# A change to a kernel

A Trainium2 kernel in raw Bass. Each change is traced through the code before it is run; then its result is given, and at the end why.

## The kernel

This version passes the check below. Parts that the changes do not touch are left out, as marked.

~~~python
from contextlib import ExitStack
import concourse.bass as bass
from concourse import mybir
F32 = mybir.dt.float32
F16 = mybir.dt.float16
I32 = mybir.dt.int32
ALU = mybir.AluOpType
ACT = mybir.ActivationFunctionType
AX = mybir.AxisListType
P = 128
SCALE = 16.0
NEG = -3.0e38
PAD = 8
ROWS_AT = (8, 9, 10, 11)
TILE_AT = (2, 34)
G_AT, U_AT = (0, 8), (4, 12)
SILU_AT, MUL_AT = (4, 5, 12, 13), (8, 9, 16, 17)
HI_AT, LO_AT = (10, 11, 18, 19), (11, 12, 19, 20)
DOWN_AT = (16, 17, 18, 19, 22, 23, 24, 25)
SHIFT_AT, Y_AT = 22, 27
TURN_X_AT, X_OUT_AT = (61, 29), (62, 30)
TAKE_AT = (61, 29)
BURST_AT = range(22, 28)
XW_AT = ((3, 5, 7, 25, 45, 49), (4, 22, 24, 46, 48, 56))
UPDATE_AT = (26, 27, 28, 29, 30, 31, 32, 33, 34, 35, 36, 37, 39, 40, 41, 42, 43, 45, 47, 50, 51, 52)
FIRST = 4
def build(nc, xT, x, h0T, wx, wh, bias, gateT, w_all, tok0, out):
    B, T, D = x.shape
    H = wh.shape[0]
    E = gateT.shape[2]
    KC = H // P
    TOK = B * T
    STEPS = P // B
    NBLK = T // STEPS
    PAIRS = NBLK // 2
    WIN = 2 * STEPS
    WCOL = w_all.shape[2]
    INNER = WCOL // (3 * KC)
    HALF = INNER // 2
    IC = INNER // P
    HC = IC // 2
    QC = IC // 4 * P
    GU = KC * 2 * INNER
    CHUNK = 512
    NCH = E * WCOL // CHUNK
    RING = 4
    REGION = TOK + P
    ROW = 2 * H
    ROWP = H + PAD
    WINDOW = 2 * E
    FQ = 2 * (NBLK - FIRST)
    LEAST = FQ + 4
    QMAX = FQ + 2 * TOK // P + E - 1
    NQ = QMAX + 2 * WINDOW
    RT = 21
    UP = len(UPDATE_AT)
    UP_FROM = 2
    assert KC == 2 and B == 2 and HALF == 512 and 2 * NCH <= 3 * STEPS and FIRST % 2 == 0
    rows_dram = nc.dram_tensor("expert_rows", (E * REGION + WINDOW * P, ROWP), F32, kind="Internal").ap()
    acc = nc.dram_tensor("accumulated", (TOK + P, H), F32, kind="Internal").ap()
    w_cols = w_all.rearrange("p e c -> p (e c)")
    with ExitStack() as ctx:
        def sb(name, shape, dt):
            return ctx.enter_context(nc.sbuf_tensor(name, shape, dt))
        def ps(name, shape, dt):
            return ctx.enter_context(nc.psum_tensor(name, shape, dt))
        def sem(name):
            return ctx.enter_context(nc.semaphore(name))
        w_hi = sb("w_hi", [P, E, WCOL], F16)
        w_lo = sb("w_lo", [P, E, WCOL], F16)
        w_hi_cols = w_hi[:].rearrange("p e c -> p (e c)")
        w_lo_cols = w_lo[:].rearrange("p e c -> p (e c)")
        ident32 = sb("ident32", [P, P], F32)
        ident16 = sb("ident16", [P, P], F16)
        tri = sb("tri", [P, P], F16)
        all1 = sb("all1", [P, P], F16)
        wx_sb = sb("wx_sb", [P, 2, H], F32)
        wh_hi = sb("wh_hi", [P, 2, H], F16)
# ... lines 79 to 106 left out
        small = sb("small", [1, 448], F32)
        cut, at = {}, 0
        for name, n in dict(cmp=P, cnt=E, full=E, new=E, upto=E, step=E, had=E + 1, place=1, floor=1, qi=1, left=1,
                            ej=WINDOW, sj=WINDOW, gj=WINDOW, irow=WINDOW, qrow=NBLK, frow=NBLK, tri8=E * E).items():
            cut[name] = small[0:1, at:at + n]
            at += n
        cmp, cnt, full, new, upto, step_e, had, place, floor, qi, left, ej, sj, gj, irow, qrow, frow, tri8 = cut.values()
        qi, left = qi.bitcast(I32), left.bitcast(I32)
# ... lines 115 to 117 left out
        xrow_meta = xrow[:, H:H + 2]
        x_T = sb("x_T", [P, 2 * KC, P], F16)
        meta_in = sb("meta_in", [P, 2], F32)
        place_now = sb("place_now", [P, 1], I32)
        weight_now = sb("weight_now", [P, 1], F32)
        y_sb = sb("y_sb", [P, H], F32)
        arena = sb("arena", [P, 2 * INNER], F32)
        hid = arena[:, 0:INNER]
        hT_hi = arena[:, INNER:INNER + INNER // 2].bitcast(F16)
        hT_lo = arena[:, INNER + INNER // 2:2 * INNER].bitcast(F16)
        stage = arena[:].rearrange("p (a c) -> p a c", a=RING)
        wh_sb = stage[:, 0, :].rearrange("p (k n) -> p k n", k=2)
        gate_sb = stage[:, 1, 0:2 * E].rearrange("p (k e) -> p k e", k=2)
        bank = [ps(f"bank{n}", [P, 512], F32) for n in range(8)]
        xw = bank[0:2]
        h32 = bank[2]
        p_y = bank[6]
        misc = bank[7]
        p_x = misc[:, 0:ROW // 2].bitcast(F16)
        p_rows = p_x
        p_lg = misc[:, 0:E]
        p_rank = misc[:, 256:256 + E]
        p_cnt = misc[:, 320:320 + E]
        BETWEEN = dict(g=(bank[3], bank[3]), u=(bank[4], bank[4]))
        AFTER = dict(g=(bank[3], bank[0]), u=(bank[4], bank[1]))
        spare = bank[5]
        s_w = sem("weights_in")
        s_x = [sem("x_in0"), sem("x_in1")]
        s_st = [sem(f"stage_in{n}") for n in range(RING)]
        s_c = sem("consts_vector")
        s_cp = sem("consts_pool")
        s_padc = sem("pad_made")
        s_prep = sem("weights_split")
        s_xw = sem("xw_done")
        s_clr = sem("xw_cleared")
# ... lines 153 to 166 left out
        s_fill = sem("padded")
        s_acc = sem("accumulator_started")
        s_xrow = sem("tile_in")
        s_xtp = sem("tile_turned")
        s_xt = sem("tile_T")
        s_g = sem("gate_done")
        s_u = sem("up_done")
        s_sil = sem("silu_done")
        s_hid = sem("hidden_done")
        s_hhi = sem("hT_hi_done")
        s_hlo = sem("hT_lo_done")
        s_d = sem("down_done")
        s_mt = sem("meta_moved")
        s_y = sem("y_ready")
        s_scat = sem("y_added")
        s_scat_last = sem("y_added_last")
        s_out = sem("out_written")
        block = ctx.enter_context(nc.Block())
        def preact(i, t):
            c = i * P + (t // 2) * 4
            return xw[t % 2][:, c:c + 4]
        def is0(v):
            return isinstance(v, int) and v == 0
        def entry(eng, which, q):
            a = queue[0:1, which, q:q + 1] if isinstance(q, int) else queue[0:1, which, bass.ds(q, 1)]
            return eng.value_load(a, min_val=0, max_val=(E - 1, E * REGION + (WINDOW - 1) * P)[which])
        def tiles_left(eng):
            return eng.value_load(left, min_val=0, max_val=QMAX - LEAST)
        def split_of(blk, tt):
            n = blk * STEPS + tt - 4 if isinstance(blk, int) else -1
            return n if 0 <= n < 2 * NCH else None
        def half_stage(n):
            return stage[:, n // 2 % RING, (n % 2) * CHUNK // 2:(n % 2 + 1) * CHUNK // 2]
        def modes(pr, i):
            blk = pr * 2 + i if isinstance(pr, int) else None
            return dict(routes=blk != 0, tiles=blk is None or blk >= FIRST, ahead=blk is None or blk >= FIRST - 1,
                        last=blk == NBLK - 1)
        def tiles_last(eng):
            eng.wait_ge(s_up, UP * (NBLK - UP_FROM + 1) + 1)
            return tiles_left(eng)
        @block.sync
        def _(sp):
# ... lines 209 to 216 left out
            def load_x(blk, i):
                sp.wait_ge(s_xw, blk + 1)
                sp.dma_start(xt[:, i], xT[:, :, bass.ds((blk + 2) * P, P)]).then_inc(s_x[i], 16)
            def load_tile(q):
                if not is0(q):
                    sp.wait_ge(s_xtp, q)
                    sp.wait_ge(s_mt, 3 * q - 2)
                row = entry(sp, 1, q)
                sp.dma_start(xrow[:], rows_dram[bass.ds(row, P), :]).then_inc(s_xrow, 16)
            def load_tile_a(blk):
                sp.wait_ge(s_up, UP * (blk - UP_FROM + 1))
                sp.wait_ge(s_sc, scattered)
                sp.reg_add(scattered, scattered, 32)
                load_tile(2 * (blk + 1 - FIRST))
# ... lines 231 to 258 left out
            for e in range(E):
                n = sp.value_load(counts_i[0:1, e:e + 1], min_val=0, max_val=TOK)
                sp.dma_start(rows_dram[bass.ds(n + e * REGION, P), :], pad[:]).then_inc(s_fill, 16)
            sp.wait_ge(s_fill, 16 * E)
            sp.wait_ge(s_sc, 32 * NBLK)
# ... lines 264 to 271 left out
        def _(pe):
            def xw_mm(i, p, q, start=False):
                m, k = q // 3, q % 3
                dst = xw[p][:, i * P:(i + 1) * P].rearrange("p (t c b) -> p t c b", c=2, b=B)[:, :, m, :]
                flags = dict(start=start, stop=False, skip_group_check=True)
                if k == 0:
                    return pe.matmul(dst, b_sb[0:1, m * P:(m + 1) * P], ones[0:1, :], **flags)
                mv = xt[:, i, k - 1, :].rearrange("p (t a b) -> p t a b", a=2, b=B)[:, :, p, :]
                return pe.matmul(dst, wx_sb[:, k - 1, m * P:(m + 1) * P], mv, **flags)
            def next_xw(blk, i, tt):
                for p in range(2):
                    if tt in XW_AT[p]:
                        q = XW_AT[p].index(tt)
                        if tt == min(XW_AT[0] + XW_AT[1]):
                            pe.wait_ge(s_x[1 - i], 16 * ((blk + 1) // 2 + 1) if isinstance(blk, int) else
                                       (blk - i) * 8 + 16 * (1 + i))
                        mm = xw_mm(1 - i, p, q)
                        if tt == max(XW_AT[0] + XW_AT[1]):
                            mm.then_inc(s_xw, 1)
            def route(i, gi, tt):
                if tt == 1:
                    n = 0
                    for k in range(2):
                        for hp, gp in ((hi, gate_hi), (hi, gate_lo), (lo, gate_hi)):
                            mm = pe.matmul(p_lg, hp[:, i, k, :], gp[:, k, :], start=(n == 0), stop=(n == 5))
                            n += 1
                    mm.then_inc(s_lg, 1)
                if tt in (4, 6):
                    pe.wait_ge(s_rt, gi * RT + 1)
                    src = hi if tt == 4 else lo
                    for k in range(2):
                        c = (0 if tt == 4 else H) + k * P
                        mm = pe.transpose(p_rows[:, c:c + P], src[:, i, k, :], ident16[:])
                    mm.then_inc(s_tr, 1)
                if tt == 14:
                    pe.wait_ge(s_rows, gi * 4 + 4)
                    pe.wait_ge(s_rt, gi * RT + 13)
                    pe.matmul(p_rank, tri[:], chosen[:], start=True, stop=False)
                    pe.matmul(p_rank, all1[:], seen[:, i, :], start=False, stop=True)
                    pe.matmul(p_cnt, all1[:], seen[:, 1 - i, :], start=False, stop=True,
                              skip_group_check=True).then_inc(s_rk, 1)
            def turn_x(q):
                pe.wait_ge(s_xrow, 16 * (q + 1))
                for c in range(2 * KC):
                    mm = pe.transpose(p_x[:, c * P:(c + 1) * P], xrow16[:, c * P:(c + 1) * P], ident16[:])
                mm.then_inc(s_xtp, 1)
            def gate_up(e, up, c, banks):
                h, a = c // HC, up * INNER + c * P
                dst = banks["u" if up else "g"][h][:, (c % HC) * P:(c % HC + 1) * P]
                n = 0
                for k in range(KC):
                    for w, xpart in ((w_hi, k), (w_hi, KC + k), (w_lo, k)):
                        lhs = w[:, bass.ds(e, 1), k * 2 * INNER + a:k * 2 * INNER + a + P]
                        mm = pe.matmul(dst, lhs.rearrange("p a c -> p (a c)"), x_T[:, xpart, :],
                                       start=(n == 0), stop=(n == 3 * KC - 1), skip_group_check=True)
                        n += 1
                if c % HC == HC - 1:
                    mm.then_inc(s_u if up else s_g, 1)
            def down(e, q, c):
                if c % HC == 0:
                    pe.wait_ge(s_hlo, 4 * q + 6 + 2 * (c // HC))
                for n, (hp, w) in enumerate(((hT_hi, w_hi), (hT_hi, w_lo), (hT_lo, w_hi))):
                    rhs = w[:, bass.ds(e, 1), GU + c * H:GU + (c + 1) * H].rearrange("p a c -> p (a c)")
                    mm = pe.matmul(p_y[:, 0:H], hp[:, c * P:(c + 1) * P], rhs, start=(c == 0 and n == 0),
                                   stop=(c == IC - 1 and n == 2))
                if c == IC - 1:
                    mm.then_inc(s_d, 1)
            def keep_warm(n):
                while n > 0:
                    pe.matmul(spare[:, 0:min(n, 4) * P], wh_hi[:, 0, 0:P], w_hi_cols[:, 0:min(n, 4) * P],
                              start=True, stop=True, skip_group_check=True)
                    n -= 4
            experts = {}
            def tile(blk, a, tt):
                q = 2 * (blk - FIRST) + a
                busy = False
                for up in range(2):
                    at = (G_AT, U_AT)[up]
                    for h in range(2):
                        if tt == at[h]:
                            if h == 0 and not up:
                                pe.wait_ge(s_xt, 2 * q + 2)
                                experts[a] = entry(pe, 0, q)
                            pe.wait_ge(s_hid if up else s_sil, 4 * q + 2 * h + 1)
                        if at[h] <= tt < at[h] + HC:
                            gate_up(experts[a], up, HC * h + tt - at[h], BETWEEN)
                            busy = True
                if tt in DOWN_AT:
                    down(experts[a], q, DOWN_AT.index(tt))
                    busy = True
                return busy
            def step(blk, i, tt, routes, tiles, ahead, last):
                t = i * STEPS + tt
                n = blk * STEPS + tt
                pi, pt = (i, tt - 1) if tt else (1 - i, STEPS - 1)
                if tt in (2, 3):
                    pe.wait_ge(s_clr, 2 * blk + tt - 1)
                pe.wait_ge(s_hi, n + 1)
                for w in (wh_hi, wh_lo):
                    for m in range(2):
                        for k in range(2):
                            pe.matmul(preact(i, tt)[:, B * m:B * m + B], w[:, k, m * P:(m + 1) * P],
                                      hi[:, pi, k, B * pt:B * pt + B], start=False, stop=False, skip_group_check=True)
                pe.wait_ge(s_lo, n + 1)
                for m in range(2):
                    for k in range(2):
                        mm = pe.matmul(preact(i, tt)[:, B * m:B * m + B], wh_hi[:, k, m * P:(m + 1) * P],
                                       lo[:, pi, k, B * pt:B * pt + B], start=False, stop=False, skip_group_check=True)
                mm.then_inc(s_pre, 1)
                if not last:
                    next_xw(blk, i, tt)
                if routes:
                    if tt == 1 and tiles:
                        pe.wait_ge(s_xt, 4 * (blk - FIRST) + 2)
                    route(1 - i, blk - 1, tt)
                if tiles:
                    a = tile(blk, 0, tt - TILE_AT[0])
                    b = tile(blk, 1, tt - TILE_AT[1])
                    if tt in BURST_AT:
                        keep_warm(5 if a or b else 9)
                    elif not (a or b) and tt != 1:
                        keep_warm(6)
                    if tt == TURN_X_AT[1]:
                        pe.wait_ge(s_up, UP * (blk - UP_FROM) + 1)
                        turn_x(2 * (blk - FIRST) + 1)
                if ahead and tt == TURN_X_AT[0]:
                    if not tiles:
                        pe.wait_ge(s_up, UP * (blk - UP_FROM) + 1)
                    turn_x(2 * (blk + 1 - FIRST))
                if ahead and not tiles and tt >= STEPS - 8:
                    keep_warm(9)
            def pair(pr):
                for i in range(2):
                    for tt in range(STEPS):
                        step(pr * 2 + i, i, tt, **modes(pr, i))
# ... lines 407 to 410 left out
            for p in range(2):
                for q in range(6):
                    mm = xw_mm(0, p, q, start=(q == 0))
            mm.then_inc(s_xw, 1)
            pair(0)
            pair(1)
            with pe.Fori(FIRST // 2, PAIRS - 1) as pr:
                pair(pr)
            pair(PAIRS - 1)
            def all_gate_up(q, halves=(0, 1)):
                if 0 in halves:
                    experts[0] = entry(pe, 0, q)
                    pe.wait_ge(s_xt, 2 * q + 2)
                    pe.wait_ge(s_hid, 4 * q + 1)
                for h in halves:
                    for up in range(2):
                        for c in range(HC):
                            gate_up(experts[0], up, h * HC + c, AFTER)
            def all_down(q, turn=None):
                e = entry(pe, 0, q)
                for c in range(IC):
                    if c == HC and turn is not None:
                        turn_x(turn)
                    down(e, q, c)
            pe.wait_ge(s_hi, T + 1)
            pe.wait_ge(s_lo, T + 1)
            pe.wait_ge(s_xt, 2 * FQ + 2)
            route(1, NBLK - 1, 1)
            all_gate_up(FQ, (0,))
            route(1, NBLK - 1, 4)
            route(1, NBLK - 1, 6)
            all_gate_up(FQ, (1,))
            route(1, NBLK - 1, 14)
            pe.wait_ge(s_up, UP * (NBLK - UP_FROM) + 1)
            turn_x(FQ + 1)
            all_down(FQ)
            all_gate_up(FQ + 1)
            m = tiles_last(pe)
            turn_x(FQ + 2)
            with pe.Fori(FQ + 2, m + LEAST - 1) as q:
                all_gate_up(q)
                all_down(q - 1, q + 1)
            all_gate_up(m + LEAST - 1)
            all_down(m + LEAST - 2)
            all_down(m + LEAST - 1)
        @block.scalar
        def _(act):
            def route(gi, tt):
                if tt in ROWS_AT:
                    n = ROWS_AT.index(tt)
                    act.wait_ge(s_tr, gi * 2 + 2)
                    if n == 0 and not is0(gi):
                        act.wait_ge(s_sc, gi * 32)
                    cols = slice((n % 2) * H, (n % 2 + 1) * H)
                    act.copy(rows16[:, n // 2, cols], p_rows[:, cols]).then_inc(s_rows, 1)
                if tt == 12:
                    act.wait_ge(s_rt, gi * RT + 10)
                    act.activation(st[:, 6:7], st[:, 5:6], ACT.Tanh, scale=0.5 / SCALE).then_inc(s_tanh, 1)
            def x_out(q, parts=(0, 1)):
                for n in parts:
                    act.wait_ge(s_xtp, q + 1)
                    act.copy(x_T[:, KC * n:KC * (n + 1), :].rearrange("p c t -> p (c t)"),
                             p_x[:, KC * n * P:KC * (n + 1) * P]).then_inc(s_xt, 1)
            def silu(q, j, banks):
                if j % 2 == 0:
                    act.wait_ge(s_g, 2 * q + 1 + j // 2)
                act.wait_ge(s_hlo, 4 * q + j + 1)
                act.activation(hid[:, j * QC:(j + 1) * QC], banks["g"][j // 2][:, (j % 2) * QC:(j % 2 + 1) * QC],
                               ACT.Silu, scale=1 / SCALE).then_inc(s_sil, 1)
            def hidden_hi(q, j):
                act.wait_ge(s_hid, 4 * q + j + 2)
                act.copy(hT_hi[:, j * QC:(j + 1) * QC], hid[:, j * QC:(j + 1) * QC]).then_inc(s_hhi, 1)
            def weigh(q):
                act.wait_ge(s_d, q + 1)
                act.wait_ge(s_mt, 3 * q + 3)
                act.activation(y_sb[:], p_y[:, 0:H], ACT.Copy, scale=weight_now[:, 0:1]).then_inc(s_y, 1)
            def tile(blk, a, tt):
                q = 2 * (blk - FIRST) + a
                if tt in SILU_AT:
                    silu(q, SILU_AT.index(tt), BETWEEN)
                if tt in HI_AT:
                    hidden_hi(q, HI_AT.index(tt))
                if tt == Y_AT:
                    weigh(q)
            def split(n):
                c, cols = n // 2, slice(n * CHUNK // 2, (n + 1) * CHUNK // 2)
                act.wait_ge(s_st[c % RING], 16 * (c // RING + 1))
                act.activation(w_hi_cols[:, cols], half_stage(n), ACT.Copy, scale=SCALE).then_inc(s_ch, 1)
            def step(blk, i, tt, routes, tiles, ahead, last):
                n = blk * STEPS + tt
                act.wait_ge(s_pre, n + 1)
                src = preact(i, tt).rearrange("p (c b) -> p c b", c=2)
                act.activation(hi[:, i, :, B * tt:B * tt + B], src, ACT.Tanh, scale=1 / SCALE).then_inc(s_hi, 1)
                act.activation(h32[:, 4 * (tt % 2):4 * (tt % 2) + 4], preact(i, tt), ACT.Tanh,
                               scale=1 / SCALE).then_inc(s_h32, 1)
                if routes:
                    route(blk - 1, tt)
                if tiles:
                    tile(blk, 0, tt - TILE_AT[0])
                    tile(blk, 1, tt - TILE_AT[1])
                    if 0 <= tt - X_OUT_AT[1] < 2:
                        x_out(2 * (blk - FIRST) + 1, (tt - X_OUT_AT[1],))
                if ahead and 0 <= tt - X_OUT_AT[0] < 2:
                    x_out(2 * (blk + 1 - FIRST), (tt - X_OUT_AT[0],))
                if split_of(blk, tt) is not None:
                    split(split_of(blk, tt))
            def pair(pr):
                for i in range(2):
                    for tt in range(STEPS):
                        step(pr * 2 + i, i, tt, **modes(pr, i))
            act.wait_ge(s_w, 96)
            act.activation(st[:, 7:8], h0[:, 0, 0:1], ACT.Silu).then_inc(s_sil, 1)
            act.copy(hi[:, 1, :, P - B:P], h0[:]).then_inc(s_hi, 1)
            pair(0)
            pair(1)
            with act.Fori(FIRST // 2, PAIRS - 1) as pr:
                pair(pr)
            pair(PAIRS - 1)
            def all_silu(q):
                for j in range(4):
                    silu(q, j, AFTER)
            def all_hi(q):
                for j in range(4):
                    hidden_hi(q, j)
            for tt in ROWS_AT:
                route(NBLK - 1, tt)
            route(NBLK - 1, 12)
            all_silu(FQ)
            all_hi(FQ)
            x_out(FQ + 1)
            weigh(FQ)
            all_silu(FQ + 1)
            m = tiles_last(act)
            x_out(FQ + 2)
            all_hi(FQ + 1)
            with act.Fori(FQ + 2, m + LEAST - 1) as q:
                all_silu(q)
                x_out(q + 1)
                weigh(q - 1)
                all_hi(q)
            all_silu(m + LEAST - 1)
            weigh(m + LEAST - 2)
            all_hi(m + LEAST - 1)
            weigh(m + LEAST - 1)
        @block.vector
        def _(v):
            def route(i, gi, tt):
                def done(k):
                    v.wait_ge(s_rt, gi * RT + k)
                def op(o):
                    o.then_inc(s_rt, 1)
# ... lines 562 to 588 left out
                if tt == 10:
                    done(8)
                    op(v.tensor_reduce(st[:, 4:5], pick[:], AX.X, ALU.max))
                    op(v.tensor_tensor(st[:, 5:6], st[:, 0:1], st[:, 1:2], ALU.subtract))
                if tt == 11:
                    done(10)
# ... lines 595 to 623 left out
            def update(n, k, flush=False):
                if k == 15:
                    regs["at"] = v.value_load(qi, min_val=0, max_val=QMAX)
                if k:
                    v.wait_ge(s_up, UP * n + k + (1 if flush else 0))
                j3 = cmp[:, 0:WINDOW * E].rearrange("p (j e) -> p j e", e=E)
                q3 = cmp[:, 0:E * NBLK].rearrange("p (e q) -> p e q", e=E)
                e3 = cmp[:, 0:E * E].rearrange("p (e q) -> p e q", e=E)
                def each(a):
                    return a.unsqueeze(1).to_broadcast([1, WINDOW, E])
# ... lines 634 to 640 left out
                elif k == 3:
                    o = v.tensor_tensor(new, full, had[:, 0:E], ALU.subtract)
                elif k == 4:
                    o = v.tensor_tensor(e3, tri8, new.unsqueeze(1).to_broadcast([1, E, E]), ALU.mult)
# ... lines 645 to 650 left out
                elif k == 8:
                    o = v.tensor_tensor(step_e, had[:, 1:E + 1], had[:, 0:E], ALU.subtract)
                elif k == 9:
                    o = v.tensor_tensor(step_e, step_e, new, ALU.subtract)
                elif k == 10:
                    o = v.tensor_tensor(j3, j3, each(step_e), ALU.mult)
# ... lines 657 to 665 left out
                elif k == 15:
                    o = v.tensor_scalar(queue[0:1, 0, bass.ds(regs["at"], WINDOW)], ej, float(E - 1), None, ALU.min)
                elif k == 16:
                    o = v.tensor_copy(queue[0:1, 1, bass.ds(regs["at"], WINDOW)], gj)
                elif k == 17:
                    o = v.tensor_copy(had[:, 0:E], full)
# ... lines 672 to 676 left out
                elif k == 20:
                    o = v.tensor_copy(qi, place)
                else:
                    o = v.tensor_scalar(left, place, -float(LEAST), 0.0, ALU.add, ALU.max)
                o.then_inc(s_up, 1)
            regs = {}
            def times_up(q, j, banks):
                v.wait_ge(s_sil, 4 * q + 2 + j)
                v.wait_ge(s_u, 2 * q + 1 + j // 2)
                part = hid[:, j * QC:(j + 1) * QC]
                v.scalar_tensor_tensor(out=part, in0=banks["u"][j // 2][:, (j % 2) * QC:(j % 2 + 1) * QC],
                                       scalar=1 / SCALE, in1=part, op0=ALU.mult, op1=ALU.mult).then_inc(s_hid, 1)
            def hidden_lo(q, j):
                v.wait_ge(s_hhi, 4 * q + j + 1)
                cols = slice(j * QC, (j + 1) * QC)
                v.tensor_tensor(hT_lo[:, cols], hid[:, cols], hT_hi[:, cols], ALU.subtract).then_inc(s_hlo, 1)
            def take(q):
                v.wait_ge(s_xrow, 16 * (q + 1))
                if not is0(q):
                    v.wait_ge(s_mt, 3 * q)
                v.tensor_copy(meta_in[:], xrow_meta).then_inc(s_mt, 1)
            def shift(q):
                v.wait_ge(s_mt, 3 * q + 1)
                if not is0(q):
                    v.wait_ge(s_scat, 16 * q)
                v.tensor_copy(place_now[:], meta_in[:, 0:1]).then_inc(s_mt, 1)
                v.tensor_copy(weight_now[:], meta_in[:, 1:2]).then_inc(s_mt, 1)
            def tile(blk, a, tt):
                q = 2 * (blk - FIRST) + a
                if tt in MUL_AT:
                    times_up(q, MUL_AT.index(tt), BETWEEN)
                if tt in LO_AT:
                    hidden_lo(q, LO_AT.index(tt))
                if tt == SHIFT_AT:
                    shift(q)
            def split(n):
                v.wait_ge(s_ch, n + 1)
                cols = slice(n * CHUNK // 2, (n + 1) * CHUNK // 2)
                v.scalar_tensor_tensor(out=w_lo_cols[:, cols], in0=half_stage(n), scalar=SCALE,
                                       in1=w_hi_cols[:, cols], op0=ALU.mult, op1=ALU.subtract).then_inc(s_cl, 1)
            def step(blk, i, tt, routes, tiles, ahead, last):
                n = blk * STEPS + tt
                v.wait_ge(s_h32, n + 1)
                v.tensor_tensor(lo[:, i, :, B * tt:B * tt + B],
                                h32[:, 4 * (tt % 2):4 * (tt % 2) + 4].rearrange("p (c b) -> p c b", c=2),
                                hi[:, i, :, B * tt:B * tt + B], ALU.subtract).then_inc(s_lo, 1)
                if tt < 2:
                    v.memset(xw[tt % 2][:, (1 - i) * P:(2 - i) * P], 0.0).then_inc(s_clr, 1)
                if routes:
                    route(1 - i, blk - 1, tt)
                    if not isinstance(blk, int) or blk >= UP_FROM:
                        if tt == 16:
                            update(blk - UP_FROM, 0)
                        if tt in UPDATE_AT[1:]:
                            update(blk - UP_FROM, UPDATE_AT.index(tt))
                if tiles:
                    tile(blk, 0, tt - TILE_AT[0])
                    tile(blk, 1, tt - TILE_AT[1])
                    if tt == TAKE_AT[1]:
                        take(2 * (blk - FIRST) + 1)
                if ahead and tt == TAKE_AT[0]:
                    take(2 * (blk + 1 - FIRST))
                if split_of(blk, tt) is not None:
                    split(split_of(blk, tt))
            def pair(pr):
                for i in range(2):
                    for tt in range(STEPS):
                        step(pr * 2 + i, i, tt, **modes(pr, i))
# ... lines 745 to 749 left out
            v.memset(place, 0.0)
            v.memset(qi.bitcast(F32), 0.0).then_inc(s_hlo, 4)
            v.memset(floor, -2.0).then_inc(s_hid, 1)
            v.wait_ge(s_w, 96)
            v.tensor_scalar(wh_hi[:], wh_sb, SCALE, None, ALU.mult).then_inc(s_prep, 1)
            v.tensor_scalar(gate_hi[:], gate_sb, SCALE, None, ALU.mult).then_inc(s_prep, 1)
            v.tensor_scalar(wx_sb[:], wx_sb[:], SCALE, None, ALU.mult).then_inc(s_prep, 1)
            v.tensor_scalar(b_sb[:], b_sb[:], SCALE, None, ALU.mult).then_inc(s_prep, 1)
            v.wait_ge(s_prep, 4)
            v.scalar_tensor_tensor(out=wh_lo[:], in0=wh_sb, scalar=SCALE, in1=wh_hi[:],
                                   op0=ALU.mult, op1=ALU.subtract).then_inc(s_prep, 1)
            v.scalar_tensor_tensor(out=gate_lo[:], in0=gate_sb, scalar=SCALE, in1=gate_hi[:],
                                   op0=ALU.mult, op1=ALU.subtract).then_inc(s_prep, 1)
            v.wait_ge(s_hi, 1)
            v.tensor_tensor(lo[:, 1, :, P - B:P], h0[:], hi[:, 1, :, P - B:P], ALU.subtract).then_inc(s_lo, 1)
            v.wait_ge(s_cp, 5)
            v.wait_ge(s_padc, 3)
            v.wait_ge(s_hid, 1)
            pair(0)
            pair(1)
            with v.Fori(FIRST // 2, PAIRS - 1) as pr:
                pair(pr)
            pair(PAIRS - 1)
            def all_times_up(q):
                for j in range(4):
                    times_up(q, j, AFTER)
            def all_lo(q):
                for j in range(4):
                    hidden_lo(q, j)
            for tt in range(2, 14):
                route(1, NBLK - 1, tt)
            all_times_up(FQ)
            for tt in range(15, 20):
                route(1, NBLK - 1, tt)
            last = NBLK - UP_FROM
            update(last, 0)
            v.wait_ge(s_up, UP * last + 1)
            v.tensor_copy(counts_i[:], cnt).then_inc(s_up, 1)
# ... lines 788 to 790 left out
            for k in range(1, UP):
                update(last, k, flush=True)
            all_times_up(FQ + 1)
            m = tiles_last(v)
            all_lo(FQ + 1)
            shift(FQ + 1)
            take(FQ + 2)
            with v.Fori(FQ + 2, m + LEAST - 1) as q:
                all_times_up(q)
                all_lo(q)
                shift(q)
                take(q + 1)
            all_times_up(m + LEAST - 1)
            all_lo(m + LEAST - 1)
            shift(m + LEAST - 1)
        @block.gpsimd
        def _(pool):
            def iota(out, pattern, base_, mult=0):
                return pool.iota(out, pattern, base=base_, channel_multiplier=mult,
                                 allow_small_or_imprecise_dtypes=True)
            pool.memset(ident32[:], 0.0).then_inc(s_cp, 1)
            pool.memset(tri[:], 1.0).then_inc(s_cp, 1)
            pool.memset(tri8, 1.0).then_inc(s_padc, 1)
            pool.memset(pad[:], 0.0).then_inc(s_padc, 1)
            pool.wait_ge(s_cp, 2)
            pool.affine_select(out=ident32[:], in_=ident32[:], compare_op=ALU.not_equal, fill=1.0, base=0,
                               pattern=[[-1, P]], channel_multiplier=1).then_inc(s_cp, 1)
            pool.affine_select(out=tri[:], in_=tri[:], compare_op=ALU.is_gt, fill=0.0, base=0,
                               pattern=[[1, P]], channel_multiplier=-1)
            iota(rev[:], [[-1, E]], E)
            iota(base[:], [[REGION, E]], 0).then_inc(s_cp, 1)
            pool.wait_ge(s_cp, 4)
            pool.tensor_copy(ident16[:], ident32[:]).then_inc(s_cp, 1)
            pool.wait_ge(s_padc, 2)
            pool.affine_select(out=tri8, in_=tri8, compare_op=ALU.is_ge, fill=0.0, base=0,
                               pattern=[[1, E], [-1, E]], channel_multiplier=0)
            iota(irow, [[1, WINDOW]], 0)
            iota(qrow, [[P, NBLK]], P)
            iota(frow, [[P, NBLK]], 1)
            iota(pad[:, H:H + 1], [[0, 1]], TOK, 1).then_inc(s_padc, 1)
            routed = pool.alloc_register("routed_count")
            ready = pool.alloc_register("ready_count")
            pool.reg_mov(routed, RT)
            pool.reg_mov(ready, 1)
            def scatter_rows():
                pool.wait_ge(s_cp, 5)
                pool.wait_ge(s_rt, routed)
                for k in range(2):
                    pool.indirect_dma_start(rows_dram, bass.IndirectOffsetOnAxis(ap=slot[:, k:k + 1], axis=0),
                                            rows[:, k, :], None).then_inc(s_sc, 16)
                pool.reg_add(routed, routed, RT)
            def add_results(s=s_scat):
                pool.wait_ge(s_acc, 16 * (2 + WINDOW))
                pool.wait_ge(s_y, ready)
                pool.indirect_dma_start(acc, bass.IndirectOffsetOnAxis(ap=place_now[:, 0:1], axis=0),
                                        y_sb[:], None, compute_op=ALU.add).then_inc(s, 16)
                pool.reg_add(ready, ready, 1)
            for _ in range(FIRST - 1):
                scatter_rows()
            with pool.Fori(FIRST, NBLK):
                scatter_rows()
                add_results()
                add_results()
            scatter_rows()
            add_results()
            add_results()
            m = tiles_last(pool)
            with pool.Fori(FQ + 2, m + LEAST - 1):
                add_results()
            add_results(s_scat_last)
def kernel(x, cond_1024, L0_cond_Wx, L0_cond_Wh, L0_cond_b, L0_ffn_gate_w, L0_ffn_wg, L0_ffn_wu, L0_ffn_wd):
# ... lines 862 to 869 left out
    def chunks(m):
        return np.ascontiguousarray(m.reshape(kc, P, *m.shape[1:]).swapaxes(0, 1))
# ... lines 872 to 887 left out
    args = [nc.dram_tensor(k, v.shape, mybir.dt.from_np(v.dtype), kind="ExternalInput").ap() for k, v in arrays.items()]
    out = nc.dram_tensor("out", x.shape, F32, kind="ExternalOutput").ap()
# ... lines 890 to 893 left out
~~~

## The check

Each version is built for the chip and then run in the instruction-level simulator with its race detector on. The run must end, and the outputs must be finite and agree with the reference within bounds. A version can fail by a data race, a semaphore race, a deadlock, NaN or inf, wrong values, a read of memory that it has not written, or a refusal by the build. The simulator fills memory that was never written with NaN and refuses most reads of bytes that still belong to an earlier tile. The race detector takes semaphore waits and drains, with what follows from them, as order. Queue order serves between TensorE's matmuls and transposes, except in the row-tile case below; on another engine it does not order a compute instruction's write after an earlier compute instruction's read, whatever the distance. It also counts as data races, when nothing orders them, two engines on one PSUM bank and 32-partition quadrant, reads included; two matmuls from different row tiles of one tiling mode into one bank and quadrant; and two Pool instructions in which different Q7 cores both read or both write the same 16 partitions, the cores being counted from each operand's start partition. A wait on an engine's compute instruction covers its earlier compute instructions. Most reads of SBUF or PSUM bytes last written under another tensor's name are refused, padding included.

## Change 1, to the kernel above

~~~diff
--- before.py
+++ after.py
@@ -11,17 +11,18 @@
 SCALE = 16.0
 NEG = -3.0e38
 PAD = 8
-ROWS_AT = (8, 9, 10, 11)
+ROWS_AT = (7, 8, 9, 10)
 TILE_AT = (2, 34)
-G_AT, U_AT = (0, 8), (4, 12)
-SILU_AT, MUL_AT = (4, 5, 12, 13), (8, 9, 16, 17)
-HI_AT, LO_AT = (10, 11, 18, 19), (11, 12, 19, 20)
-DOWN_AT = (16, 17, 18, 19, 22, 23, 24, 25)
-SHIFT_AT, Y_AT = 22, 27
-TURN_X_AT, X_OUT_AT = (61, 29), (62, 30)
-TAKE_AT = (61, 29)
-BURST_AT = range(22, 28)
-XW_AT = ((3, 5, 7, 25, 45, 49), (4, 22, 24, 46, 48, 56))
+G_AT, U_AT = (0, 6), (3, 9)
+SILU_AT, MUL_AT = (3, 4, 9, 10), (6, 7, 12, 13)
+TURN_AT = (12, 13, 18, 19)
+HI_AT, LO_AT = (14, 15, 20, 21), (15, 16, 21, 22)
+DOWN_AT = (20, 21, 22, 23, 24, 25, 26, 27)
+SHIFT_AT, Y_AT = 24, 28
+TURN_X_AT, X_OUT_AT = (60, 28), ((61, 63), (29, 31))
+TAKE_AT = (60, 28)
+BURST_AT = range(8, 14)
+XW_AT = ((17, 19, 31, 33, 49, 51), (16, 18, 30, 32, 48, 50))
 UPDATE_AT = (26, 27, 28, 29, 30, 31, 32, 33, 34, 35, 36, 37, 39, 40, 41, 42, 43, 45, 47, 50, 51, 52)
 FIRST = 4
 def build(nc, xT, x, h0T, wx, wh, bias, gateT, w_all, tok0, out):
@@ -138,9 +139,8 @@
         p_lg = misc[:, 0:E]
         p_rank = misc[:, 256:256 + E]
         p_cnt = misc[:, 320:320 + E]
-        BETWEEN = dict(g=(bank[3], bank[3]), u=(bank[4], bank[4]))
-        AFTER = dict(g=(bank[3], bank[0]), u=(bank[4], bank[1]))
-        spare = bank[5]
+        BETWEEN = dict(g=(bank[3], bank[3]), u=(bank[4], bank[4]), h=(bank[5], bank[5]))
+        AFTER = dict(g=(bank[3], bank[0]), u=(bank[4], bank[1]), h=(bank[5], bank[2]))
         s_w = sem("weights_in")
         s_x = [sem("x_in0"), sem("x_in1")]
         s_st = [sem(f"stage_in{n}") for n in range(RING)]
@@ -173,6 +173,7 @@
         s_u = sem("up_done")
         s_sil = sem("silu_done")
         s_hid = sem("hidden_done")
+        s_th = sem("hidden_turned")
         s_hhi = sem("hT_hi_done")
         s_hlo = sem("hT_lo_done")
         s_d = sem("down_done")
@@ -315,18 +316,27 @@
                 for c in range(2 * KC):
                     mm = pe.transpose(p_x[:, c * P:(c + 1) * P], xrow16[:, c * P:(c + 1) * P], ident16[:])
                 mm.then_inc(s_xtp, 1)
-            def gate_up(e, up, c, banks):
-                h, a = c // HC, up * INNER + c * P
-                dst = banks["u" if up else "g"][h][:, (c % HC) * P:(c % HC + 1) * P]
-                n = 0
-                for k in range(KC):
-                    for w, xpart in ((w_hi, k), (w_hi, KC + k), (w_lo, k)):
-                        lhs = w[:, bass.ds(e, 1), k * 2 * INNER + a:k * 2 * INNER + a + P]
-                        mm = pe.matmul(dst, lhs.rearrange("p a c -> p (a c)"), x_T[:, xpart, :],
-                                       start=(n == 0), stop=(n == 3 * KC - 1), skip_group_check=True)
-                        n += 1
-                if c % HC == HC - 1:
+            def gate_up(e, up, h, banks, n0, n1):
+                prods = [(xpart, w, k) for k in range(KC) for xpart, w in ((k, w_hi), (KC + k, w_hi), (k, w_lo))]
+                dst = banks["u" if up else "g"][h]
+                for n in range(n0, n1):
+                    xpart, w, k = prods[n]
+                    a = k * 2 * INNER + up * INNER + h * HALF
+                    rhs = w[:, bass.ds(e, 1), a:a + HALF].rearrange("p a c -> p (a c)")
+                    mm = pe.matmul(dst[:], x_T[:, xpart, :], rhs, start=(n == 0), stop=(n == 3 * KC - 1),
+                                   skip_group_check=True)
+                if n1 == 3 * KC:
                     mm.then_inc(s_u if up else s_g, 1)
+            def turn_hidden(q, j, banks):
+                pe.wait_ge(s_hid, 4 * q + j + 2)
+                h, half = j // 2, banks["h"][j // 2]
+                if j % 2 == 0:
+                    pe.wait_ge(s_hlo, 4 * q + 2 * h + (4 if banks is BETWEEN else 2))
+                for n in range(HC // 2):
+                    a = (j % 2) * QC + n * P
+                    mm = pe.transpose(half[:, a:a + P], hid[:, j * QC + n * P:j * QC + (n + 1) * P], ident32[:])
+                if j % 2:
+                    mm.then_inc(s_th, 1)
             def down(e, q, c):
                 if c % HC == 0:
                     pe.wait_ge(s_hlo, 4 * q + 6 + 2 * (c // HC))
@@ -338,7 +348,7 @@
                     mm.then_inc(s_d, 1)
             def keep_warm(n):
                 while n > 0:
-                    pe.matmul(spare[:, 0:min(n, 4) * P], wh_hi[:, 0, 0:P], w_hi_cols[:, 0:min(n, 4) * P],
+                    pe.matmul(bank[3][:, 0:min(n, 4) * P], wh_hi[:, 0, 0:P], w_hi_cols[:, 0:min(n, 4) * P],
                               start=True, stop=True, skip_group_check=True)
                     n -= 4
             experts = {}
@@ -346,16 +356,21 @@
                 q = 2 * (blk - FIRST) + a
                 busy = False
                 for up in range(2):
-                    at = (G_AT, U_AT)[up]
                     for h in range(2):
-                        if tt == at[h]:
+                        at = (G_AT, U_AT)[up][h]
+                        if tt == at:
                             if h == 0 and not up:
                                 pe.wait_ge(s_xt, 2 * q + 2)
                                 experts[a] = entry(pe, 0, q)
                             pe.wait_ge(s_hid if up else s_sil, 4 * q + 2 * h + 1)
-                        if at[h] <= tt < at[h] + HC:
-                            gate_up(experts[a], up, HC * h + tt - at[h], BETWEEN)
+                        if at <= tt < at + 3:
+                            gate_up(experts[a], up, h, BETWEEN, 2 * (tt - at), 2 * (tt - at) + 2)
                             busy = True
+                if tt in TURN_AT:
+                    turn_hidden(q, TURN_AT.index(tt), BETWEEN)
+                    busy = True
+                    if tt == TURN_AT[1]:
+                        pe.wait_ge(s_sil, 4 * q + 5)
                 if tt in DOWN_AT:
                     down(experts[a], q, DOWN_AT.index(tt))
                     busy = True
@@ -388,9 +403,9 @@
                     a = tile(blk, 0, tt - TILE_AT[0])
                     b = tile(blk, 1, tt - TILE_AT[1])
                     if tt in BURST_AT:
-                        keep_warm(5 if a or b else 9)
+                        pass
                     elif not (a or b) and tt != 1:
-                        keep_warm(6)
+                        keep_warm(4 if tt in XW_AT[0] + XW_AT[1] else 6)
                     if tt == TURN_X_AT[1]:
                         pe.wait_ge(s_up, UP * (blk - UP_FROM) + 1)
                         turn_x(2 * (blk - FIRST) + 1)
@@ -424,8 +439,10 @@
                     pe.wait_ge(s_hid, 4 * q + 1)
                 for h in halves:
                     for up in range(2):
-                        for c in range(HC):
-                            gate_up(experts[0], up, h * HC + c, AFTER)
+                        gate_up(experts[0], up, h, AFTER, 0, 3 * KC)
+            def all_turn(q):
+                for j in range(4):
+                    turn_hidden(q, j, AFTER)
             def all_down(q, turn=None):
                 e = entry(pe, 0, q)
                 for c in range(IC):
@@ -443,15 +460,19 @@
             route(1, NBLK - 1, 14)
             pe.wait_ge(s_up, UP * (NBLK - UP_FROM) + 1)
             turn_x(FQ + 1)
+            all_turn(FQ)
+            all_gate_up(FQ + 1)
             all_down(FQ)
-            all_gate_up(FQ + 1)
+            all_turn(FQ + 1)
             m = tiles_last(pe)
             turn_x(FQ + 2)
             with pe.Fori(FQ + 2, m + LEAST - 1) as q:
                 all_gate_up(q)
                 all_down(q - 1, q + 1)
+                all_turn(q)
             all_gate_up(m + LEAST - 1)
             all_down(m + LEAST - 2)
+            all_turn(m + LEAST - 1)
             all_down(m + LEAST - 1)
         @block.scalar
         def _(act):
@@ -474,12 +495,12 @@
             def silu(q, j, banks):
                 if j % 2 == 0:
                     act.wait_ge(s_g, 2 * q + 1 + j // 2)
-                act.wait_ge(s_hlo, 4 * q + j + 1)
                 act.activation(hid[:, j * QC:(j + 1) * QC], banks["g"][j // 2][:, (j % 2) * QC:(j % 2 + 1) * QC],
                                ACT.Silu, scale=1 / SCALE).then_inc(s_sil, 1)
-            def hidden_hi(q, j):
-                act.wait_ge(s_hid, 4 * q + j + 2)
-                act.copy(hT_hi[:, j * QC:(j + 1) * QC], hid[:, j * QC:(j + 1) * QC]).then_inc(s_hhi, 1)
+            def hidden_hi(q, j, banks):
+                act.wait_ge(s_th, 2 * q + 1 + j // 2)
+                act.copy(hT_hi[:, j * QC:(j + 1) * QC],
+                         banks["h"][j // 2][:, (j % 2) * QC:(j % 2 + 1) * QC]).then_inc(s_hhi, 1)
             def weigh(q):
                 act.wait_ge(s_d, q + 1)
                 act.wait_ge(s_mt, 3 * q + 3)
@@ -489,7 +510,7 @@
                 if tt in SILU_AT:
                     silu(q, SILU_AT.index(tt), BETWEEN)
                 if tt in HI_AT:
-                    hidden_hi(q, HI_AT.index(tt))
+                    hidden_hi(q, HI_AT.index(tt), BETWEEN)
                 if tt == Y_AT:
                     weigh(q)
             def split(n):
@@ -508,10 +529,10 @@
                 if tiles:
                     tile(blk, 0, tt - TILE_AT[0])
                     tile(blk, 1, tt - TILE_AT[1])
-                    if 0 <= tt - X_OUT_AT[1] < 2:
-                        x_out(2 * (blk - FIRST) + 1, (tt - X_OUT_AT[1],))
-                if ahead and 0 <= tt - X_OUT_AT[0] < 2:
-                    x_out(2 * (blk + 1 - FIRST), (tt - X_OUT_AT[0],))
+                    if tt in X_OUT_AT[1]:
+                        x_out(2 * (blk - FIRST) + 1, (X_OUT_AT[1].index(tt),))
+                if ahead and tt in X_OUT_AT[0]:
+                    x_out(2 * (blk + 1 - FIRST), (X_OUT_AT[0].index(tt),))
                 if split_of(blk, tt) is not None:
                     split(split_of(blk, tt))
             def pair(pr):
@@ -531,15 +552,15 @@
                     silu(q, j, AFTER)
             def all_hi(q):
                 for j in range(4):
-                    hidden_hi(q, j)
+                    hidden_hi(q, j, AFTER)
             for tt in ROWS_AT:
                 route(NBLK - 1, tt)
             route(NBLK - 1, 12)
             all_silu(FQ)
+            x_out(FQ + 1)
             all_hi(FQ)
-            x_out(FQ + 1)
+            all_silu(FQ + 1)
             weigh(FQ)
-            all_silu(FQ + 1)
             m = tiles_last(act)
             x_out(FQ + 2)
             all_hi(FQ + 1)
@@ -686,10 +707,11 @@
                 part = hid[:, j * QC:(j + 1) * QC]
                 v.scalar_tensor_tensor(out=part, in0=banks["u"][j // 2][:, (j % 2) * QC:(j % 2 + 1) * QC],
                                        scalar=1 / SCALE, in1=part, op0=ALU.mult, op1=ALU.mult).then_inc(s_hid, 1)
-            def hidden_lo(q, j):
+            def hidden_lo(q, j, banks):
                 v.wait_ge(s_hhi, 4 * q + j + 1)
                 cols = slice(j * QC, (j + 1) * QC)
-                v.tensor_tensor(hT_lo[:, cols], hid[:, cols], hT_hi[:, cols], ALU.subtract).then_inc(s_hlo, 1)
+                v.tensor_tensor(hT_lo[:, cols], banks["h"][j // 2][:, (j % 2) * QC:(j % 2 + 1) * QC],
+                                hT_hi[:, cols], ALU.subtract).then_inc(s_hlo, 1)
             def take(q):
                 v.wait_ge(s_xrow, 16 * (q + 1))
                 if not is0(q):
@@ -706,7 +728,7 @@
                 if tt in MUL_AT:
                     times_up(q, MUL_AT.index(tt), BETWEEN)
                 if tt in LO_AT:
-                    hidden_lo(q, LO_AT.index(tt))
+                    hidden_lo(q, LO_AT.index(tt), BETWEEN)
                 if tt == SHIFT_AT:
                     shift(q)
             def split(n):
@@ -775,7 +797,7 @@
                     times_up(q, j, AFTER)
             def all_lo(q):
                 for j in range(4):
-                    hidden_lo(q, j)
+                    hidden_lo(q, j, AFTER)
             for tt in range(2, 14):
                 route(1, NBLK - 1, tt)
             all_times_up(FQ)
~~~

### Trace

1. Hunks in order.
- Constants: `ROWS_AT` moves one step earlier. The gate, up, silu, mul, hi, lo, down, shift and weigh steps are retimed. `TURN_AT` is new; `TURN_X_AT`, `X_OUT_AT`, `TAKE_AT`, `BURST_AT` and `XW_AT` move.
- Banks: `spare` goes; `h` is banks 5/5 in `BETWEEN` and 5/2 in `AFTER`.
- New semaphore `s_th`.
- `gate_up` swaps operands (`x_T` stationary, 512 weight columns moving). New `turn_hidden` transposes `hid` in fp32 into the `h` bank.
- `keep_warm` writes `bank[3]`.
- PE `tile`: two matmuls a step, the turns, a wait on `s_sil`.
- PE `step`: warm-up counts.
- PE tail: `all_turn` added, order changed.
- ScalarE `silu` loses its `s_hlo` wait; `hidden_hi` reads the `h` bank after `s_th`.
- ScalarE `x_out` steps and tail order.
- VectorE `hidden_lo` reads the `h` bank instead of `hid`.

2. Numbers. `B == 2` gives STEPS = 64; `KC == 2` gives H = 256; `HALF == 512` gives INNER = 1024, IC = 8, HC = 4, QC = 256. `s_sil` and `s_hid` start at 1, `s_hlo` at 4. After part j of tile q: `s_sil` = `s_hid` = 4q+j+2, `s_hhi` = 4q+j+1, `s_hlo` = 4q+j+5. After half h, `s_th` = 2q+h+1. Tile time 0 is step 2 for a = 0 and step 34 for a = 1. The first tile is q = 0 in block 4.

3. Operands. `pe.matmul(dst[:], x_T[:, xpart, :], rhs)` is [128,128] against [128,512] and fills one bank with tokens on partitions. The last slice, k = 1, up = 1, h = 1, is columns 3584..4095, below GU = 4096. The transposes take fp32 `hid` and `ident32` into an fp32 bank, dtype unchanged. Pool finishes `ident32` before copying `ident16` from it; the PE's opening waits are left out. ScalarE and VectorE may read PSUM, and `hidden_lo` has one PSUM input. No ground for a refusal appears.

4. Banks 3 and 4, q = 0. Gate half 0 runs at tile times 0–2 and raises `s_g` to 1; silu reads at 3 and 4. Gate half 1 at time 6 waits `s_sil` ≥ 3, which is silu part 1. Up half 0 runs at 3–5, `times_up` reads at 6 and 7, and up half 1 at 9 waits `s_hid` ≥ 3. For q = 1, gate half 0 waits `s_sil` ≥ 5 and up half 0 waits `s_hid` ≥ 5, the last parts of q = 0. Each overwrite has its wait.

5. Can `keep_warm` hit bank 3 under a silu read? The tile is busy at times 0–13 and 18–27, so warm-ups fall at steps 16–19, 30–33, 48–51, 62, 63 and 0. At time 13 the PE runs `pe.wait_ge(s_sil, 4 * q + 5)`, after silu part 3. The next gate group opens with `start=(n == 0)`, and no warm-up lies inside a group. In block 3 the bank has no reader yet.

6. The removed `s_hlo` wait guarded `hid`. Its last reader is now `turn_hidden(q-1, 3)`. `silu(q, 0)` waits `s_g` ≥ 2q+1, raised by a later PE matmul, and that wait covers the PE's earlier instructions. The turn had itself waited `s_hid`, so `times_up(q-1)` is covered too. `hT_hi` is rewritten after `s_th`, which covers `down(q-1)`; `hT_lo` follows through `s_hhi`.

7. Writes to bank 5. Turn 0 (time 12) waits `s_hid` ≥ 4q+2 and `s_hlo` ≥ 4q+4, the last `hidden_lo` of q−1, or the initial 4 for q = 0. Turns 0 and 1 fill columns 0:512 before `s_th` = 1. Turn 2 (time 18) waits `s_hlo` ≥ 6, which is `hidden_lo(0, 1)` at time 16, itself behind `s_hhi` ≥ 2. TensorE against the readers is ordered both ways, and every column read was written first.

8. The two readers of bank 5, q = 0, block 4.
- Step 16, ScalarE: `hidden_hi(0, 0)` reads columns 0:256, `s_hhi` = 1.
- Step 17, ScalarE: two tanh (`s_hi`, `s_h32`), then `hidden_hi(0, 1)` reads columns 256:512 on all 128 partitions.
- Step 17, VectorE: `LO_AT[0]` = 15, so `hidden_lo(0, 0)` reads columns 0:256 of the same bank.

Is the VectorE read after the ScalarE one? It waits `s_hhi` ≥ 4q+j+1 = 1, which is part 0 only, and `s_h32` of step 17, raised before `hidden_hi(0, 1)` is issued. No.

Is the ScalarE read after the VectorE one? It waits `s_th` ≥ 1, raised at step 15, and `s_pre` of step 17, whose matmuls waited `s_lo` from VectorE's step 16. `hidden_lo(0, 0)` comes later than that. No.

VectorE's `route` lines for step 17 are left out. The same pair recurs at step 23 (`hidden_hi(0, 3)` against `hidden_lo(0, 2)`) and at step 49 for q = 1, beyond the range 2..19 over which the tail calls `route` and on no entry of `UPDATE_AT`. The Trainium skill, "PSUM — Partial Sum Buffer", states that a ScalarE read with a VectorE read on one bank and quadrant collides even at disjoint columns. The check counts that as a data race. Before the change both engines read `hid` in SBUF, where these two reads do not conflict.

9. Does anything fail earlier?
- `XW_AT[0]` is all odd and `XW_AT[1]` all even, so step tt writes the bank that `preact(i, tt)` does not use. The previous step's reads of it are behind `s_hi` and `s_lo`. The minimum 16 follows the `s_clr` waits at steps 2 and 3.
- `ROWS_AT` 7 waits `s_tr` ≥ 2·gi+2, raised at PE step 6. VectorE's reads of `p_lg` are left out; the PE waits `s_rt` ≥ gi·RT+1 before those transposes.
- `turn_x(0)` at step 60 of block 3 needs `load_tile_a`, released by the update at step 52. `x_out` at 61 and 63 brings `s_xt` to 2 before step 1 of block 4.

None of these stops the run before block 4.

10. Later waits in the loop. `down` waits `s_hlo` ≥ 4q+6 at time 20 (given at 16) and 4q+8 at time 24 (given at 22). `shift` at steps 26 and 58 precedes `take` at 28 and 60, as `s_mt` ≥ 3q needs. `weigh` at time 28 follows `s_d` at 27. No cycle forms.

11. Tail. `AFTER` waits `s_hlo` ≥ 4q+2 for bank 5 and 4q+4 for bank 2; these equal `hidden_lo(q-1, 1)` and `hidden_lo(q-1, 3)` once the loop's last tile is past. `all_turn(q-1)` precedes `all_gate_up(q)` on the PE, so `hid` stays guarded. `all_hi` against `all_lo` repeats the unordered pair of step 8 on banks 5 and 2. Some VectorE tail lines are left out.

12. Forecast. The build should accept the kernel and blocks 0–3 should run clean. The first fault expected is the unordered ScalarE and VectorE reads of bank 5 in the first tile, `hidden_hi(0, 1)` against `hidden_lo(0, 0)`. No printed wait orders them on any schedule, and the pair returns twice in every tile. The tail repeats it later. A data race is the expected report.

Verdict before the run: it fails with a data race (chance of passing: 4 in 100).

### Result

The version failed with a data race.

~~~text
PsumBankConflict: PSUM bank conflict (core 0): DVE READ(bank5) and the earlier Activation READ(bank5) both use PSUM bank 5, partitions 0-31, and nothing orders them: the earlier instruction is Activation instruction #770 and engine DVE is only synchronized with Activation instructions through #769.
Prior Instruction I-12691 : ACT TensorCopy wait:S[hidden_turned]>=R[Activation_tmp_12595] out=[dt.float16@arena_set+2304:[[4096, 128], [1, 256]]] in=[dt.float32@bank5_set+256:[[512, 128], [1, 256]]]  update:S[hT_hi_done]++1
Current Instruction I-15392 : DVE TensorTensor wait:S[hT_hi_done]>=R[DVE_tmp_15389] out=[dt.float16@arena_set+3072:[[4096, 128], [1, 256]]] in=[dt.float32@bank5_set:[[512, 128], [1, 256]], dt.float16@arena_set+2048:[[4096, 128], [1, 256]]] op=AluOpType.subtract  update:S[hT_lo_done]++1
~~~

## Trying a fix

Step 8 found this. `hidden_hi(0, 1)` is Activation #770, reading bank5+256; `hidden_lo(0, 0)` reads bank5+0, and its `s_hhi` count reaches only #769, part 0. VectorE must wait for the half's second copy in both schedules; `hidden_lo` serves both `BETWEEN` and `AFTER`.

~~~diff
--- before.py
+++ after.py
@@ -709,5 +709,5 @@
                                        scalar=1 / SCALE, in1=part, op0=ALU.mult, op1=ALU.mult).then_inc(s_hid, 1)
             def hidden_lo(q, j, banks):
-                v.wait_ge(s_hhi, 4 * q + j + 1)
+                v.wait_ge(s_hhi, 4 * q + 2 * (j // 2) + 2)
                 cols = slice(j * QC, (j + 1) * QC)
                 v.tensor_tensor(hT_lo[:, cols], banks["h"][j // 2][:, (j % 2) * QC:(j % 2 + 1) * QC],
~~~

Parts 0 and 1 now wait for 4q+2, parts 2 and 3 for 4q+4, so both ScalarE reads of a half come first. The next half's ScalarE reads follow `s_th`, whose turns waited for `s_hlo`. `hidden_hi(q, 1)` needs nothing from the delayed VectorE instruction, so no cycle forms. The left-out VectorE tail lines remain the main risk, since the first fault may have hidden one there. Chance of passing: 85 in 100.

The patched version passed the check.

The pass confirms that waiting for both ScalarE copies of a half closes the conflict, in the loop and in the tail. The patch cures the fault; the added order is the order needed. One reading in the cause is wrong: "its `s_hhi` count reaches only #769, part 0". #769 is the instruction directly before #770, by step 8 the `s_h32` tanh of step 17; part 0 came at step 16. The left-out VectorE tail and PE opening brought no fault. The chip was not tried.

## Why change 1 failed

Two engines on one PSUM bank and 32-partition quadrant conflict, reads and disjoint columns included: the message applies this rule, and the Trainium skill, "PSUM — Partial Sum Buffer", states it. In the passing kernel the same-part wait sufficed because both engines read `hid` in SBUF.

By that page, overlapping reads on a chip raise `PSUM_COLLISION` and mostly return wrong data (not run).

The trace in hindsight. The forecast was right, and step 8 decided it. The offsets in the message match that pair of parts. The message does not print q, but a count of the printed ScalarE instructions puts `hidden_hi(0, 1)` at 578 + 24·E, which is 770 for E = 8. E is not printed, so the first tile is likely.

Step 8's doubt about VectorE's left-out `route` lines is settled: nothing there ordered the pair. Steps 3, 9 and 11 rested partly on left-out lines; the patched version built and ran to the end. The failing run did not reach the tail pair of step 11, and the patched version orders it too, since `all_lo` uses the repaired wait.

To carry over. When a buffer that ScalarE and VectorE both read in parts moves from SBUF to PSUM, recheck the waits between the two readers per bank and quadrant: a wait for the same part leaves the other engine's next part in that bank unordered.
